# A change to a kernel

A Trainium2 kernel in Tile for eight cores. Each change is traced through the code before it is run; then its result is given, and at the end why.

## The inputs

From the reference program:

~~~python
kernel_name = 'mk_xattn_ffn_d1_seqx_r8_e41e6f'
~~~

The reference program's inputs, by name, type and shape, before any split over the cores:

~~~text
x: bfloat16 [32, 64, 256]
ctx_2048: bfloat16 [32, 64, 256]
L0_ffn_gate_kernel: bfloat16 [256, 8]
L0_ffn_w0_kernel: bfloat16 [8, 256, 512]
L0_ffn_w1_kernel: bfloat16 [8, 256, 512]
L0_ffn_wo_kernel: bfloat16 [8, 512, 256]
~~~

## The kernel

This version passes the check below.

~~~python
import numpy as np
from concourse import mybir, bass
ACT = mybir.ActivationFunctionType
ALU = mybir.AluOpType
BF = mybir.dt.bfloat16
F32 = mybir.dt.float32
I32 = mybir.dt.int32
NE, D, M = 8, 256, 512
NT, NH, C = 2, 16, 64
NWARM = 8
def input_shard_spec():
    m = ("core_a", "core_b", "hbm")
    return {"x": (m, None, None), "ctx_2048": (m, None, None)}
def _consts():
    p = np.arange(128)
    ident = np.eye(128)
    tri = (p[:, None] < p[None, :]).astype(np.float32) - 256.0 * np.eye(128)
    hm = (p[:, None] // 8 == np.arange(NH)[None, :]).astype(np.float32)
    iota = np.broadcast_to(np.arange(C) - 256.0, (128, C))
    ones = np.full((128, 128), 1.0 / D)
    return hm, np.concatenate([ident, tri, iota, ones], axis=1)
def kernel(tc, ins, outs):
    nc = tc.nc
    x, ctx = ins["x"], ins["ctx_2048"]
    gate, w0, w1, wo = (ins["L0_ffn_" + n + "_kernel"] for n in ("gate", "w0", "w1", "wo"))
    out = outs[0]
    import ml_dtypes
    hm_np, k_np = _consts()
    kd = nc.inline_tensor(k_np.astype(ml_dtypes.bfloat16), name="kconst")
    hd = nc.inline_tensor(hm_np.astype(np.float32), name="kheads")
    KW = k_np.shape[1]
    ENG = mybir.EngineType
    with tc.tile_pool(name="cst", bufs=1) as cst, tc.tile_pool(name="wts", bufs=1) as wts, \
            tc.tile_pool(name="act", bufs=1) as act, tc.tile_pool(name="pt", bufs=4) as ptp, \
            tc.tile_pool(name="ps", bufs=3, space=bass.MemoryType.PSUM) as ps, \
            tc.tile_pool(name="po", bufs=1, space=bass.MemoryType.PSUM) as po, \
            tc.tile_pool(name="pm", bufs=1, space=bass.MemoryType.PSUM) as pm:
        xs = act.tile([128, NT, 256], BF, name="xs")
        cs = act.tile([128, NT, 256], BF, name="cs")
        kc = cst.tile([128, KW], BF, name="kc")
        hm = cst.tile([128, NH], F32, name="hm")
        gb = wts.tile([128, 2, NE], BF, name="gb")
        xv = x[:, :, :].flatten_outer_dims().rearrange("(t p) d -> p t d", t=NT)
        cv = ctx[:, :, :].flatten_outer_dims().rearrange("(t p) d -> p t d", t=NT)
        nc.sync.dma_start(out=xs[:, 0], in_=xv[:, 0])
        nc.scalar.dma_start(out=cs[:], in_=cv)
        nc.sync.dma_start(out=hm[:], in_=hd[:, :])
        nc.sync.dma_start(out=xs[:, 1], in_=xv[:, 1])
        nc.sync.dma_start(out=kc[:], in_=kd[:, :])
        nc.sync.dma_start(out=gb[:], in_=gate[:, :].rearrange("(k p) e -> p k e", p=128))
        ident, tri = kc[:, 0:128], kc[:, 128:256]
        iota, ones = kc[:, 256:256 + C], kc[:, 256 + C:384 + C]
        w0s, w1s, wos = [], [], []
        for e in range(NE):
            a = wts.tile([128, 2, M], BF, name=f"w0_{e}")
            b = wts.tile([128, 2, M], BF, name=f"w1_{e}")
            c = wts.tile([128, 4, D], BF, name=f"wo_{e}")
            nc.sync.dma_start(out=a[:], in_=w0[e].rearrange("(k p) m -> p k m", p=128))
            nc.sync.dma_start(out=b[:], in_=w1[e].rearrange("(k p) m -> p k m", p=128))
            nc.sync.dma_start(out=c[:], in_=wo[e].rearrange("(k p) d -> p k d", p=128))
            w0s.append(a), w1s.append(b), wos.append(c)
        warm = cst.tile([128, 512], BF, name="warm")
        e0 = cst.tile([128, 2], F32, name="e0")
        eps = cst.tile([128, 1], F32, name="eps")
        q = act.tile([128, NT, 256], BF, name="q")
        kms = [[act.tile([128, 256], BF, name=f"km{t}_{h}") for h in range(NH)] for t in range(NT)]
        vT = [act.tile([128, 2, NH, 9], BF, name=f"vT{t}") for t in range(NT)]
        xT = [act.tile([128, 2, 128], BF, name=f"xT{t}") for t in range(NT)]
        gh = wts.tile([128, 2, NE], BF, name="gh")
        gl = wts.tile([128, 2, NE], BF, name="gl")
        mv = [act.tile([128, 2], F32, name=f"mv{t}") for t in range(NT)]
        rs = [act.tile([128, 1], F32, name=f"rs{t}") for t in range(NT)]
        x1 = [act.tile([128, 256], F32, name=f"x1_{t}") for t in range(NT)]
        xg = [[act.tile([128, NE, C], BF, name=f"xg{t}{c}") for c in range(2)] for t in range(NT)]
        DT = [act.tile([128, 4, 128], BF, name=f"DT{t}") for t in range(NT)]
        mine = [act.tile([128, 256], BF, name=f"mine{t}") for t in range(NT)]
        every = [act.tile([128, 8, 256], BF, name=f"every{t}") for t in range(NT)]
        V, A, G, PE = nc.vector, nc.scalar, nc.gpsimd, nc.tensor
        def stats(src, dst, tag):
            st = act.tile([128, 6], F32, name="st" + tag)
            V.bn_stats(st[:], src)
            yield
            V.bn_aggr(dst, st[:])
        def rsqrt_steps(dst, var, tag):
            v = act.tile([128, 1], F32, name="v" + tag)
            y = act.tile([128, 1], F32, name="y" + tag)
            z = act.tile([128, 1], F32, name="z" + tag)
            a = act.tile([128, 1], F32, name="a" + tag)
            b = act.tile([128, 1], F32, name="b" + tag)
            V.tensor_scalar(v[:], var, 1e-5, 256.0, ALU.add, ALU.mult)
            yield
            V.tensor_scalar(y[:].bitcast(I32), v[:].bitcast(I32), -0.5, float(0x5F3759DF), ALU.mult, ALU.add)
            yield
            V.scalar_tensor_tensor(a[:], y[:], v[:], y[:], ALU.mult, ALU.mult)
            yield
            V.scalar_tensor_tensor(z[:], a[:], -3.0, y[:], ALU.add, ALU.mult)
            yield
            V.scalar_tensor_tensor(b[:], z[:], v[:], z[:], ALU.mult, ALU.mult)
            yield
            V.scalar_tensor_tensor(dst, b[:], -12.0, z[:], ALU.add, ALU.mult)
        def mkq(t):
            V.tensor_scalar(q[:, t], xs[:, t], mv[t][:, 0:1], rs[t][:], ALU.subtract, ALU.mult)
        def mkkm(t, h, eng=V):
            eng.tensor_scalar_mul(kms[t][h][:], cs[:, t, :], hm[:, h:h + 1])
        def mkT(src, tag):
            tp = (pm if tag == "m" else po).tile([128, NT, 2, 128], BF, name="tp", tag=tag)
            for t in range(NT):
                for c in range(2):
                    PE.transpose(tp[:, t, c, :], src[:, t, c * 128:(c + 1) * 128], ident)
            return tp
        def cpv(tp, t):
            V.tensor_copy(vT[t][:, :, :, 0:8], tp[:, t].rearrange("p c (h e) -> p c h e", e=8))
        def mkgate():
            gm = pm.tile([128, NE], F32, name="gm", tag="m")
            gf = wts.tile([128, 2, NE], F32, name="gf")
            for c in range(2):
                PE.matmul(gm[:], ones, gb[:, c, :], start=c == 0, stop=c == 1)
            V.tensor_tensor(gf[:], gb[:], gm[:].unsqueeze(1).broadcast_to([128, 2, NE]), ALU.subtract)
            V.tensor_copy(gh[:], gf[:])
            V.tensor_tensor(gl[:], gf[:], gh[:], ALU.subtract)
        class Chain:
            def __init__(self, t, ops):
                self.t, self.ops = t, ops
                self.it = self.run()
            def step(self, n=1):
                for _ in range(n):
                    next(self.it, None)
            def run(self):
                t, ops = self.t, self.ops
                rc = act.tile([128, 2, NH], F32, name=f"rc{t}")
                on = act.tile([128, 2, NH, 8], BF, name=f"on{t}")
                V.reciprocal(rc[:], ops[:, :, :, 8])
                V.tensor_tensor(on[:], ops[:, :, :, 0:8],
                                rc[:].unsqueeze(3).broadcast_to([128, 2, NH, 8]), ALU.mult)
                onf = on[:].rearrange("p c h e -> p c (h e)")
                yield "on"
                tpo = pm.tile([128, 256], BF, name="tpo", tag="m")
                for mc in range(2):
                    PE.transpose(tpo[:, mc * 128:(mc + 1) * 128], onf[:, mc], ident)
                V.tensor_tensor(x1[t][:], tpo[:], xs[:, t], ALU.add)
                lg = pm.tile([128, NE], F32, name="lg", tag="m")
                k = 0
                for src in (xT[t][:], onf):
                    for c in range(2):
                        for g in (gh, gl):
                            PE.matmul(lg[:], src[:, c, :], g[:, c, :], start=k == 0, stop=k == 7)
                            k += 1
                L = act.tile([128, NE], F32, name=f"L{t}")
                mx = act.tile([128, 8], F32, name=f"mx{t}")
                mask = act.tile([128, NE], BF, name=f"mask{t}")
                mv2 = act.tile([128, 2], F32, name=f"mv2{t}")
                rs2 = act.tile([128, 1], F32, name=f"rs2{t}")
                xh = act.tile([128, 256], BF, name=f"xh{t}")
                sg = stats(x1[t][:], mv2[:], f"h{t}")
                next(sg)
                V.tensor_copy(L[:], lg[:])
                next(sg, None)
                V.max(mx[:], L[:])
                rq = rsqrt_steps(rs2[:], mv2[:, 1:2], f"h{t}")
                next(rq)
                V.tensor_scalar(mask[:], L[:], mx[:, 1:2], None, ALU.is_ge)
                next(rq)
                yield "mask"
                pp = pm.tile([128, NE], F32, name="pp", tag="m")
                PE.matmul(pp[:], tri, mask[:], start=True, stop=True)
                next(rq)
                next(rq)
                Dm = act.tile([128, NE, C], BF, name=f"D{t}")
                V.tensor_tensor(Dm[:], iota.unsqueeze(1).broadcast_to([128, NE, C]),
                                pp[:].unsqueeze(2).broadcast_to([128, NE, C]), ALU.is_equal)
                next(rq)
                next(rq, None)
                V.tensor_scalar(xh[:], x1[t][:], mv2[:, 0:1], rs2[:], ALU.subtract, ALU.mult)
                dd = act.tile([128, 1], F32, name=f"dd{t}")
                V.scalar_tensor_tensor(dd[:], mx[:, 0:1], mx[:, 1:2], rs2[:], ALU.subtract, ALU.mult)
                yield "xh"
                xp = ps.tile([128, 2, NE, C], F32, name="xp", tag="s")
                for c in range(2):
                    PE.matmul(xp[:, c].rearrange("p e s -> p (e s)"), xh[:, c * 128:(c + 1) * 128],
                              Dm[:].rearrange("p e s -> p (e s)"), start=True, stop=True)
                if t == 0:
                    V.tensor_copy(xg[t][0][:], xp[:, 0])
                else:
                    A.copy(xg[t][0][:], xp[:, 0])
                V.tensor_copy(xg[t][1][:], xp[:, 1])
                yield "xg"
                th = act.tile([128, 1], F32, name=f"th{t}")
                A.activation(th[:], dd[:], ACT.Tanh, scale=0.5)
                c2 = act.tile([128, 1], F32, name=f"c2{t}")
                cw = act.tile([128, NE], F32, name=f"cw{t}")
                V.tensor_scalar(c2[:], th[:], -0.5, 0.5, ALU.mult, ALU.add)
                V.tensor_scalar(cw[:], L[:], mx[:, 0:1], th[:], ALU.is_ge, ALU.mult)
                cwb = act.tile([128, NE], BF, name=f"cwb{t}")
                V.tensor_scalar(cwb[:], cw[:], c2[:], None, ALU.add)
                Dw = act.tile([128, NE, C], BF, name=f"Dw{t}")
                V.tensor_tensor(Dw[:], Dm[:], cwb[:].unsqueeze(2).broadcast_to([128, NE, C]), ALU.mult)
                yield "dw"
                dt_ = pm.tile([128, 4, 128], BF, name="dt_", tag="m")
                for k in range(4):
                    PE.transpose(dt_[:, k], Dw[:, 2 * k:2 * k + 2, :].rearrange("p e s -> p (e s)"), ident)
                A.copy(DT[t][:], dt_[:])
                yield "dt"
        class Moe:
            def __init__(self, t):
                self.t = t
                self.hp, self.its = {}, {}
                self.ysb = [act.tile([128, 256], BF, name=f"ysb{t}{k}") for k in range(4)]
                self.acc = None
            def h(self, k, mcs=range(4)):
                t = self.t
                if k not in self.hp:
                    self.hp[k] = ps.tile([128, 2, 4, 2, C], F32, name="hp", tag="s")
                for wi, ws in ((0, w0s), (1, w1s)):
                    for j in range(2):
                        e = 2 * k + j
                        for mc in mcs:
                            for c in range(2):
                                PE.matmul(self.hp[k][:, wi, mc, j, :], ws[e][:, c, mc * 128:(mc + 1) * 128],
                                          xg[t][c][:, e, :], start=c == 0, stop=c == 1)
            def g(self, k, mcs=range(4)):
                lo, hi = mcs[0], mcs[-1] + 1
                if k not in self.its:
                    self.its[k] = [None] * 4
                si = ptp.tile([128, 4, 2, C], BF, name="si")
                it = ptp.tile([128, 4, 2, C], BF, name="it")
                A.activation(si[:, lo:hi], self.hp[k][:, 0, lo:hi], ACT.Silu)
                V.tensor_tensor(it[:, lo:hi], si[:, lo:hi], self.hp[k][:, 1, lo:hi], ALU.mult)
                for mc in mcs:
                    self.its[k][mc] = it
            def y(self, k, mcs=range(4)):
                if mcs[0] == 0:
                    self.yp = ps.tile([128, 256], F32, name="yp", tag="s")
                for mc in mcs:
                    for j in range(2):
                        PE.matmul(self.yp[j * 64:(j + 1) * 64, :], self.its[k][mc][:, mc, j, :],
                                  wos[2 * k + j][:, mc, :], start=mc == 0, stop=mc == 3)
                if mcs[-1] == 3:
                    A.copy(self.ysb[k][:], self.yp[:])
            def s(self, k):
                if self.acc is None:
                    self.acc = po.tile([128, 256], F32, name="acc", tag="o")
                PE.matmul(self.acc[:], DT[self.t][:, k, :], self.ysb[k][:], start=k == 0, stop=k == 3)
            def fin(self):
                V.tensor_tensor(mine[self.t][:], x1[self.t][:], self.acc[:], ALU.add)
        ops_t, pts = {}, {}
        def S(i):
            t, g = divmod(i, 8)
            sp = ps.tile([128, 2, 2, 256], F32, name="sp", tag="s")
            for j in range(2):
                h = 2 * g + j
                for c in range(2):
                    PE.matmul(sp[:, j, c, :], kms[t][h][:, c * 128:(c + 1) * 128], q[:, t, :],
                              start=True, stop=True)
            pt = ptp.tile([128, 2, 2, 256], BF, name="pt")
            A.activation(pt[:], sp[:], ACT.Exp, scale=8.0 ** -0.5)
            pts[i] = pt
        def AV(i):
            t, g = divmod(i, 8)
            if g == 0:
                ops_t[t] = po.tile([128, 2, NH, 9], F32, name="ops", tag="o")
            for j in range(2):
                h = 2 * g + j
                for mc in range(2):
                    for c in range(2):
                        PE.matmul(ops_t[t][:, mc, h, :], pts[i][:, j, c, mc * 128:(mc + 1) * 128],
                                  vT[t][:, c, h, :], start=c == 0, stop=c == 1)
        with tc.collective(replica_groups=[list(range(8))], shared_outs=[e[:] for e in every], sems=2) as cc:
            with tc.manual_schedule(engines={ENG.PE, ENG.Activation, ENG.DVE}):
                V.memset(warm[:], 0.0)
                V.memset(e0[:], 1.0)
                V.memset(eps[:], 1e-5)
                G.memset(vT[0][:], 1.0)
                G.memset(vT[1][:], 1.0)
                A.activation(e0[:, 0:1], e0[:, 1:2], ACT.Sqrt)
                wp = pm.tile([128, 512], F32, name="wp", tag="m")
                for i in range(NWARM):
                    PE.matmul(wp[:], warm[:, 0:128], warm[:], start=True, stop=True)
                s0 = stats(xs[:, 0], mv[0][:], "q0")
                next(s0), next(s0, None)
                A.activation(rs[0][:], mv[0][:, 1:2], ACT.Sqrt, bias=eps[:])
                A.activation(e0[:, 0:1], e0[:, 1:2], ACT.Exp)
                tv = mkT(cs, "m")
                tx = mkT(xs, "o")
                mkkm(0, 0)
                V.reciprocal(rs[0][:], rs[0][:])
                mkkm(0, 1)
                mkq(0)
                s1 = stats(xs[:, 1], mv[1][:], "q1")
                mkkm(0, 2), mkkm(0, 3)
                cpv(tv, 0)
                for h in range(8, 16):
                    mkkm(1, h, G)
                S(0)
                S(1)
                V.tensor_copy(xT[0][:], tx[:, 0])
                V.tensor_copy(xT[1][:], tx[:, 1])
                next(s1)
                mkkm(0, 4)
                next(s1, None)
                mkkm(0, 5)
                cpv(tv, 1)
                r1 = rsqrt_steps(rs[1][:], mv[1][:, 1:2], "q1")
                for h in range(6, 16):
                    mkkm(0, h)
                    next(r1, None)
                mkq(1)
                for i in range(2, 5):
                    S(i)
                    AV(i - 2)
                mkgate()
                for h in range(8):
                    mkkm(1, h)
                for i in range(5, 10):
                    S(i)
                    AV(i - 2)
                c0 = Chain(0, ops_t[0])
                m0, m1 = Moe(0), Moe(1)
                c0.step()
                S(10)
                AV(8)
                S(11)
                c0.step()
                AV(9)
                S(12)
                AV(10)
                c0.step()
                S(13)
                AV(11)
                S(14)
                AV(12)
                c0.step()
                S(15)
                AV(13)
                A.activation(e0[:, 0:1], e0[:, 1:2], ACT.Silu)
                c0.step()
                m0.h(0)
                AV(14)
                AV(15)
                c1 = Chain(1, ops_t[1])
                c1.step()
                m0.h(1)
                m0.g(0)
                c1.step()
                c0.step()
                m0.h(2)
                m0.y(0)
                m0.g(1)
                c1.step()
                m0.h(3)
                m0.y(1)
                m0.s(0)
                c1.step()
                m0.g(2)
                m0.y(2)
                m0.s(1)
                m0.g(3)
                c1.step()
                m1.h(0)
                m0.y(3)
                m0.s(2)
                c1.step()
                m1.g(0)
                m1.h(1)
                m0.s(3)
                m0.fin()
                m1.g(1)
                m1.y(0)
                m1.h(2)
                m1.g(2)
                m1.y(1)
                m1.s(0)
                m1.h(3, [0, 1])
                m1.g(3, [0, 1])
                m1.h(3, [2, 3])
                m1.g(3, [2, 3])
                m1.y(2)
                m1.s(1)
                m1.y(3, [0, 1])
                m1.s(2)
                m1.y(3, [2, 3])
                m1.s(3)
                m1.fin()
            ov = out[:, :, :].flatten_outer_dims().rearrange("(r t p) d -> p t r d", t=NT, p=128)
            for t in range(NT):
                cc.remote_dma_broadcast_einops(every[t][:], mine[t][:], remote_sem=cc.sems[t],
                                               repeat="R P F -> S P R F")
            for t in range(NT):
                cc.wait_inc(cc.sems[t], 16, acquire=[every[t][:]])
                nc.sync.dma_start(out=ov[:, t], in_=every[t][:])
~~~

## The check

Each version is built for the chip and then run in the instruction-level simulator with its race detector on. The run must end, and the outputs must be finite and agree with the reference within bounds. A version can fail by a data race, a semaphore race, a deadlock, NaN or inf, wrong values, a read of memory that it has not written, or a refusal by the build. The simulator fills memory that was never written with NaN and refuses most reads of bytes that still belong to an earlier tile. Tile gives a tile its slot at its first write; tiles of one tag take their slots in the order in which the code first writes them, while other ready work may be reordered; a deadlock over slots is found when the kernel is built.

## Change 1, to the kernel above

~~~diff
--- before.py
+++ after.py
@@ -70,7 +70,7 @@
         gl = wts.tile([128, 2, NE], BF, name="gl")
         mv = [act.tile([128, 2], F32, name=f"mv{t}") for t in range(NT)]
         rs = [act.tile([128, 1], F32, name=f"rs{t}") for t in range(NT)]
-        x1 = [act.tile([128, 256], F32, name=f"x1_{t}") for t in range(NT)]
+        x1 = act.tile([128, 256], F32, name="x1_0")
         xg = [[act.tile([128, NE, C], BF, name=f"xg{t}{c}") for c in range(2)] for t in range(NT)]
         DT = [act.tile([128, 4, 128], BF, name=f"DT{t}") for t in range(NT)]
         mine = [act.tile([128, 256], BF, name=f"mine{t}") for t in range(NT)]
@@ -121,127 +121,166 @@
         class Chain:
             def __init__(self, t, ops):
                 self.t, self.ops = t, ops
-                self.it = self.run()
-            def step(self, n=1):
-                for _ in range(n):
-                    next(self.it, None)
-            def run(self):
+            def norm(self):
                 t, ops = self.t, self.ops
                 rc = act.tile([128, 2, NH], F32, name=f"rc{t}")
                 on = act.tile([128, 2, NH, 8], BF, name=f"on{t}")
                 V.reciprocal(rc[:], ops[:, :, :, 8])
                 V.tensor_tensor(on[:], ops[:, :, :, 0:8],
                                 rc[:].unsqueeze(3).broadcast_to([128, 2, NH, 8]), ALU.mult)
-                onf = on[:].rearrange("p c h e -> p c (h e)")
-                yield "on"
-                tpo = pm.tile([128, 256], BF, name="tpo", tag="m")
+                self.onf = on[:].rearrange("p c h e -> p c (h e)")
+            def resid(self):
+                t = self.t
+                if t == 1:
+                    self.acc = po.tile([128, 256], F32, name="acc1", tag="o")
+                    tgt = self.acc
+                else:
+                    tgt = pm.tile([128, 256], F32, name="xps", tag="m")
                 for mc in range(2):
-                    PE.transpose(tpo[:, mc * 128:(mc + 1) * 128], onf[:, mc], ident)
-                V.tensor_tensor(x1[t][:], tpo[:], xs[:, t], ALU.add)
-                lg = pm.tile([128, NE], F32, name="lg", tag="m")
+                    o = tgt[:, mc * 128:(mc + 1) * 128]
+                    PE.matmul(o, xT[t][:, mc], ident, start=mc == 0, stop=False, skip_group_check=True)
+                    PE.matmul(o, self.onf[:, mc], ident, start=False, stop=True, skip_group_check=True)
+                if t == 0:
+                    V.tensor_copy(x1[:], tgt[:])
+                    self.x1 = x1[:]
+                else:
+                    self.x1 = tgt[:]
+            def logit(self):
+                t = self.t
+                self.lg = pm.tile([128, NE], F32, name="lg", tag="m")
                 k = 0
-                for src in (xT[t][:], onf):
+                for src in (xT[t][:], self.onf):
                     for c in range(2):
                         for g in (gh, gl):
-                            PE.matmul(lg[:], src[:, c, :], g[:, c, :], start=k == 0, stop=k == 7)
+                            PE.matmul(self.lg[:], src[:, c, :], g[:, c, :], start=k == 0, stop=k == 7)
                             k += 1
-                L = act.tile([128, NE], F32, name=f"L{t}")
-                mx = act.tile([128, 8], F32, name=f"mx{t}")
-                mask = act.tile([128, NE], BF, name=f"mask{t}")
-                mv2 = act.tile([128, 2], F32, name=f"mv2{t}")
-                rs2 = act.tile([128, 1], F32, name=f"rs2{t}")
-                xh = act.tile([128, 256], BF, name=f"xh{t}")
-                sg = stats(x1[t][:], mv2[:], f"h{t}")
+            def top2(self):
+                t = self.t
+                self.L = act.tile([128, NE], F32, name=f"L{t}")
+                self.mx = act.tile([128, 8], F32, name=f"mx{t}")
+                self.mask = act.tile([128, NE], BF, name=f"mask{t}")
+                self.mv2 = act.tile([128, 2], F32, name=f"mv2{t}")
+                self.rs2 = act.tile([128, 1], F32, name=f"rs2{t}")
+                sg = stats(self.x1, self.mv2[:], f"h{t}")
                 next(sg)
-                V.tensor_copy(L[:], lg[:])
+                V.tensor_copy(self.L[:], self.lg[:])
                 next(sg, None)
-                V.max(mx[:], L[:])
-                rq = rsqrt_steps(rs2[:], mv2[:, 1:2], f"h{t}")
-                next(rq)
-                V.tensor_scalar(mask[:], L[:], mx[:, 1:2], None, ALU.is_ge)
-                next(rq)
-                yield "mask"
-                pp = pm.tile([128, NE], F32, name="pp", tag="m")
-                PE.matmul(pp[:], tri, mask[:], start=True, stop=True)
-                next(rq)
-                next(rq)
-                Dm = act.tile([128, NE, C], BF, name=f"D{t}")
-                V.tensor_tensor(Dm[:], iota.unsqueeze(1).broadcast_to([128, NE, C]),
-                                pp[:].unsqueeze(2).broadcast_to([128, NE, C]), ALU.is_equal)
-                next(rq)
-                next(rq, None)
-                V.tensor_scalar(xh[:], x1[t][:], mv2[:, 0:1], rs2[:], ALU.subtract, ALU.mult)
-                dd = act.tile([128, 1], F32, name=f"dd{t}")
-                V.scalar_tensor_tensor(dd[:], mx[:, 0:1], mx[:, 1:2], rs2[:], ALU.subtract, ALU.mult)
-                yield "xh"
+                V.max(self.mx[:], self.L[:])
+                self.rq = rsqrt_steps(self.rs2[:], self.mv2[:, 1:2], f"h{t}")
+                next(self.rq)
+                V.tensor_scalar(self.mask[:], self.L[:], self.mx[:, 1:2], None, ALU.is_ge)
+                next(self.rq)
+            def rank(self):
+                self.pp = pm.tile([128, NE], F32, name="pp", tag="m")
+                PE.matmul(self.pp[:], tri, self.mask[:], start=True, stop=True)
+            def onehot(self):
+                t = self.t
+                next(self.rq)
+                self.Dm = act.tile([128, NE, C], BF, name=f"D{t}")
+                V.tensor_tensor(self.Dm[:], iota.unsqueeze(1).broadcast_to([128, NE, C]),
+                                self.pp[:].unsqueeze(2).broadcast_to([128, NE, C]), ALU.is_equal)
+                next(self.rq)
+            def xhat(self):
+                t = self.t
+                next(self.rq)
+                next(self.rq, None)
+                self.xh = act.tile([128, 256], BF, name=f"xh{t}")
+                V.tensor_scalar(self.xh[:], self.x1, self.mv2[:, 0:1], self.rs2[:], ALU.subtract, ALU.mult)
+                self.dd = act.tile([128, 1], F32, name=f"dd{t}")
+                V.scalar_tensor_tensor(self.dd[:], self.mx[:, 0:1], self.mx[:, 1:2], self.rs2[:],
+                                       ALU.subtract, ALU.mult)
+            def gather(self):
+                t = self.t
                 xp = ps.tile([128, 2, NE, C], F32, name="xp", tag="s")
                 for c in range(2):
-                    PE.matmul(xp[:, c].rearrange("p e s -> p (e s)"), xh[:, c * 128:(c + 1) * 128],
-                              Dm[:].rearrange("p e s -> p (e s)"), start=True, stop=True)
+                    PE.matmul(xp[:, c].rearrange("p e s -> p (e s)"), self.xh[:, c * 128:(c + 1) * 128],
+                              self.Dm[:].rearrange("p e s -> p (e s)"), start=True, stop=True)
                 if t == 0:
                     V.tensor_copy(xg[t][0][:], xp[:, 0])
                 else:
                     A.copy(xg[t][0][:], xp[:, 0])
                 V.tensor_copy(xg[t][1][:], xp[:, 1])
-                yield "xg"
+            def weight(self):
+                t = self.t
                 th = act.tile([128, 1], F32, name=f"th{t}")
-                A.activation(th[:], dd[:], ACT.Tanh, scale=0.5)
+                A.activation(th[:], self.dd[:], ACT.Tanh, scale=0.5)
+                self.th = th
+            def weight2(self):
+                t, th = self.t, self.th
                 c2 = act.tile([128, 1], F32, name=f"c2{t}")
                 cw = act.tile([128, NE], F32, name=f"cw{t}")
                 V.tensor_scalar(c2[:], th[:], -0.5, 0.5, ALU.mult, ALU.add)
-                V.tensor_scalar(cw[:], L[:], mx[:, 0:1], th[:], ALU.is_ge, ALU.mult)
+                V.tensor_scalar(cw[:], self.L[:], self.mx[:, 0:1], th[:], ALU.is_ge, ALU.mult)
                 cwb = act.tile([128, NE], BF, name=f"cwb{t}")
                 V.tensor_scalar(cwb[:], cw[:], c2[:], None, ALU.add)
-                Dw = act.tile([128, NE, C], BF, name=f"Dw{t}")
-                V.tensor_tensor(Dw[:], Dm[:], cwb[:].unsqueeze(2).broadcast_to([128, NE, C]), ALU.mult)
-                yield "dw"
+                self.Dw = act.tile([128, NE, C], BF, name=f"Dw{t}")
+                V.tensor_tensor(self.Dw[:], self.Dm[:], cwb[:].unsqueeze(2).broadcast_to([128, NE, C]), ALU.mult)
+            def dtr(self):
+                t = self.t
                 dt_ = pm.tile([128, 4, 128], BF, name="dt_", tag="m")
                 for k in range(4):
-                    PE.transpose(dt_[:, k], Dw[:, 2 * k:2 * k + 2, :].rearrange("p e s -> p (e s)"), ident)
+                    PE.transpose(dt_[:, k], self.Dw[:, 2 * k:2 * k + 2, :].rearrange("p e s -> p (e s)"), ident)
                 A.copy(DT[t][:], dt_[:])
-                yield "dt"
         class Moe:
             def __init__(self, t):
                 self.t = t
                 self.hp, self.its = {}, {}
                 self.ysb = [act.tile([128, 256], BF, name=f"ysb{t}{k}") for k in range(4)]
-                self.acc = None
-            def h(self, k, mcs=range(4)):
+                self.acc = self.post = None
+            def h(self, k, hs=(0, 1)):
                 t = self.t
                 if k not in self.hp:
-                    self.hp[k] = ps.tile([128, 2, 4, 2, C], F32, name="hp", tag="s")
-                for wi, ws in ((0, w0s), (1, w1s)):
-                    for j in range(2):
-                        e = 2 * k + j
-                        for mc in mcs:
-                            for c in range(2):
-                                PE.matmul(self.hp[k][:, wi, mc, j, :], ws[e][:, c, mc * 128:(mc + 1) * 128],
-                                          xg[t][c][:, e, :], start=c == 0, stop=c == 1)
-            def g(self, k, mcs=range(4)):
-                lo, hi = mcs[0], mcs[-1] + 1
-                if k not in self.its:
-                    self.its[k] = [None] * 4
-                si = ptp.tile([128, 4, 2, C], BF, name="si")
-                it = ptp.tile([128, 4, 2, C], BF, name="it")
-                A.activation(si[:, lo:hi], self.hp[k][:, 0, lo:hi], ACT.Silu)
-                V.tensor_tensor(it[:, lo:hi], si[:, lo:hi], self.hp[k][:, 1, lo:hi], ALU.mult)
-                for mc in mcs:
-                    self.its[k][mc] = it
-            def y(self, k, mcs=range(4)):
-                if mcs[0] == 0:
-                    self.yp = ps.tile([128, 256], F32, name="yp", tag="s")
-                for mc in mcs:
-                    for j in range(2):
-                        PE.matmul(self.yp[j * 64:(j + 1) * 64, :], self.its[k][mc][:, mc, j, :],
-                                  wos[2 * k + j][:, mc, :], start=mc == 0, stop=mc == 3)
-                if mcs[-1] == 3:
-                    A.copy(self.ysb[k][:], self.yp[:])
+                    self.hp[k] = ps.tile([128, 2, 2, 2, 2, C], F32, name="hp", tag="s")
+                for b in hs:
+                    for wi, ws in ((0, w0s), (1, w1s)):
+                        for j in range(2):
+                            e = 2 * k + j
+                            for mm in range(2):
+                                mc = 2 * b + mm
+                                for c in range(2):
+                                    PE.matmul(self.hp[k][:, b, wi, mm, j, :], ws[e][:, c, mc * 128:(mc + 1) * 128],
+                                              xg[t][c][:, e, :], start=c == 0, stop=c == 1)
+            def gs(self, k, hs=(0, 1)):
+                self.its.setdefault(k, {})
+                si = ptp.tile([128, 2, 2, 2, C], BF, name="si")
+                lo, hi = hs[0], hs[-1] + 1
+                A.activation(si[:, lo:hi], self.hp[k][:, lo:hi, 0], ACT.Silu)
+                for b in hs:
+                    self.its[k][b] = (si, None)
+            def gm(self, k, hs=(0, 1)):
+                si = self.its[k][hs[0]][0]
+                it = ptp.tile([128, 2, 2, 2, C], BF, name="it")
+                lo, hi = hs[0], hs[-1] + 1
+                V.tensor_tensor(it[:, lo:hi], si[:, lo:hi], self.hp[k][:, lo:hi, 1], ALU.mult)
+                for b in hs:
+                    self.its[k][b] = (si, it)
+            def g(self, k, hs=(0, 1)):
+                self.gs(k, hs)
+                self.gm(k, hs)
+            def y(self, k, hs=(0, 1)):
+                if self.post is None:
+                    self.post = ps.tile([128, 2, 512], F32, name="post", tag="s")
+                yp = self.post[:, 0, 0:256]
+                for b in hs:
+                    for mm in range(2):
+                        mc = 2 * b + mm
+                        for j in range(2):
+                            PE.matmul(yp[j * 64:(j + 1) * 64, :], self.its[k][b][1][:, b, mm, j, :],
+                                      wos[2 * k + j][:, mc, :], start=mc == 0, stop=mc == 3)
+                if hs[-1] == 1:
+                    A.copy(self.ysb[k][:], yp)
             def s(self, k):
+                first = False
                 if self.acc is None:
-                    self.acc = po.tile([128, 256], F32, name="acc", tag="o")
-                PE.matmul(self.acc[:], DT[self.t][:, k, :], self.ysb[k][:], start=k == 0, stop=k == 3)
+                    first = True
+                    self.acc = self.post[:, 1, 0:256] if self.t == 0 else ch1.acc[:]
+                PE.matmul(self.acc, DT[self.t][:, k, :], self.ysb[k][:], start=first and self.t == 0, stop=k == 3,
+                          skip_group_check=True)
             def fin(self):
-                V.tensor_tensor(mine[self.t][:], x1[self.t][:], self.acc[:], ALU.add)
+                if self.t == 0:
+                    V.tensor_tensor(mine[0][:], x1[:], self.acc, ALU.add)
+                else:
+                    V.tensor_copy(mine[1][:], self.acc)
         ops_t, pts = {}, {}
         def S(i):
             t, g = divmod(i, 8)
@@ -313,71 +352,86 @@
                 for i in range(5, 10):
                     S(i)
                     AV(i - 2)
-                c0 = Chain(0, ops_t[0])
+                ch0 = Chain(0, ops_t[0])
                 m0, m1 = Moe(0), Moe(1)
-                c0.step()
+                ch0.norm()
                 S(10)
                 AV(8)
+                ch0.resid()
                 S(11)
-                c0.step()
                 AV(9)
+                ch0.logit()
+                ch0.top2()
                 S(12)
+                ch0.rank()
+                ch0.onehot()
                 AV(10)
-                c0.step()
+                ch0.xhat()
                 S(13)
                 AV(11)
                 S(14)
                 AV(12)
-                c0.step()
+                ch0.gather()
+                ch0.weight()
+                ch0.weight2()
                 S(15)
                 AV(13)
                 A.activation(e0[:, 0:1], e0[:, 1:2], ACT.Silu)
-                c0.step()
+                AV(14)
                 m0.h(0)
-                AV(14)
                 AV(15)
-                c1 = Chain(1, ops_t[1])
-                c1.step()
+                ch1 = Chain(1, ops_t[1])
+                ch1.norm()
+                m0.gs(0)
                 m0.h(1)
-                m0.g(0)
-                c1.step()
-                c0.step()
+                ch1.resid()
+                ch1.logit()
                 m0.h(2)
+                m0.gs(1)
+                ch1.top2()
+                m0.gm(0)
+                ch1.rank()
+                ch0.dtr()
                 m0.y(0)
-                m0.g(1)
-                c1.step()
+                ch1.onehot()
+                m0.gm(1)
+                ch1.xhat()
+                m0.gs(2)
                 m0.h(3)
+                m0.s(0)
                 m0.y(1)
-                m0.s(0)
-                c1.step()
-                m0.g(2)
+                m0.gm(2)
+                ch1.gather()
+                m0.gs(3)
+                ch1.weight()
+                m0.s(1)
                 m0.y(2)
-                m0.s(1)
-                m0.g(3)
-                c1.step()
+                m0.gm(3)
+                ch1.weight2()
                 m1.h(0)
+                m0.s(2)
                 m0.y(3)
-                m0.s(2)
-                c1.step()
-                m1.g(0)
-                m1.h(1)
+                m1.gs(0)
+                m1.gm(0)
                 m0.s(3)
                 m0.fin()
+                ch1.dtr()
+                m1.h(1)
                 m1.g(1)
                 m1.y(0)
                 m1.h(2)
                 m1.g(2)
+                m1.s(0)
                 m1.y(1)
-                m1.s(0)
-                m1.h(3, [0, 1])
-                m1.g(3, [0, 1])
-                m1.h(3, [2, 3])
-                m1.g(3, [2, 3])
+                m1.h(3, [0])
+                m1.g(3, [0])
+                m1.h(3, [1])
+                m1.g(3, [1])
+                m1.s(1)
                 m1.y(2)
-                m1.s(1)
-                m1.y(3, [0, 1])
                 m1.s(2)
-                m1.y(3, [2, 3])
+                m1.y(3, [0])
+                m1.y(3, [1])
                 m1.s(3)
                 m1.fin()
             ov = out[:, :, :].flatten_outer_dims().rearrange("(r t p) d -> p t r d", t=NT, p=128)
~~~

### Trace

1. The diff in order.
   - `x1` becomes one SBUF tile; half 1 has none.
   - `Chain` is split into methods. `resid` puts x plus attention in PSUM by matmul: tag "m" for half 0, tag "o" (`acc1`) for half 1.
   - `hp` is reshaped to `[128, 2, 2, 2, 2, C]`; `g` splits into `gs` and `gm`.
   - `yp` and half 0's `acc` move into one `post` tile, tag "s". Half 1 accumulates onto `ch1.acc`.
   - `fin` for half 1 becomes a copy.
   - The call order changes.

2. PSUM space. `post` is 2*512*4 = 4096 bytes, the same as `sp`, so tag "s" stays 3 slots of 2 banks. "m" and "o" take one bank each: 6+1+1 = 8. `xps` and `acc1` are 1 KiB, within a bank.

3. `resid` arithmetic. `xT[t][:, mc]` is [128 features, 128 tokens], and against `ident` it gives tokens by features. `onf[:, mc]` has features on partitions and (h e) tokens on columns, so its product with `ident` is what the old transpose gave. The sum is x + attention in fp32. `xT[t]` is written by `V.tensor_copy(xT[0][:], tx[:, 0])` and its twin long before.

4. Does `start=mc==0` leave columns 128 to 255 adding onto stale data?
   - mc=0, first matmul: start clears the bits and overwrites columns 0..127; the second adds.
   - mc=1: the first has no start. The Trainium skill's PSUM page says a first_mm clears bits over the whole 2 KiB bank in the written quadrants, and M=128 covers all four. Columns 128..255 therefore have clear bits and are overwritten; the second matmul adds.
   - The bank is the tile's own, so no other live tile has a group open there.

5. Half 1 accumulation: `start=first and self.t == 0` is False for every `m1.s(k)`, so k=0..3 all add onto x1 where step 4 set the bits. Between `ch1.resid` and `m1.s(3)` no other tile holds tag "o", so nothing clears them. `stop` has no effect on the bits by that page. `V.tensor_copy(mine[1][:], self.acc)` then reads x1 plus the MoE sum. The readers of pure x1, `stats` and `xhat`, come before `m1.s(0)` in the code, and Tile orders the write after them on the same tile.

6. Half 0: `m0.s(0)` has start=True on `post[:, 1, 0:256]`, byte 2048, the second bank. `y` uses bank 0. Can a start in `y` clear the accumulator? No, because the banks differ. Each `y(k)` restarts bank 0 with mc==0 after `A.copy(self.ysb[k][:], yp)` of the previous k, ordered as a write after read. For j=0 and 1 the outputs are partitions 0..63 and 64..127, separate quadrants.

7. `hp` layout: stride of b is 2*2*2*64*4 = 2048 bytes, one bank. `h(3, [0])` fills bank 0 and `h(3, [1])` bank 1, so a read of the first half by `g(3, [0])` does not share a bank with the second half's writes. Within a bank each 64-column group runs c=0 then c=1 back to back, so a later start only clears bits of finished groups. `gs` reads wi=0 and `gm` wi=1 of that bank; `gm` needs `si`, so ACT and DVE are ordered. `gm` has one PSUM input, which is legal on VectorE.

8. Slots of tag "s", bufs=3, in first-write order: xp0, sp15, hp0, hp1, hp2, post0, hp3, xp1, m1 hp0, m1 hp1, post1, m1 hp2, m1 hp3.
   - post0 at `m0.y(0)`: hp0 is freed by `gm(0)`, earlier.
   - hp3: hp1 is freed by `gm(1)`, earlier.
   - xp1: hp2 is freed by `gm(2)`, earlier.
   - m1 hp0 and hp1: hp3 is freed by `gm(3)`, xp1 by its two copies, both earlier.
   - post1 at `m1.y(0)`: post0 is freed by `m0.fin()`, earlier.
   - m1 hp2 and hp3: freed by `m1.gm(0)` and `m1.g(1)`.
   No cycle appears.

9. Tag "m", bufs=1: xps (read by the x1 copy), lg0 (copied to L), pp0 (read by `onehot`), lg1, pp1, dt_0, dt_1. The call order is `ch1.rank()`, `ch0.dtr()`, `m0.y(0)`, `ch1.onehot()`. So dt_0's first write needs pp1 released, and pp1's only reader comes later in the text. Is that a deadlock?
   - PE stops at `dtr` until `onehot` has run on DVE.
   - DVE before `onehot`: `ch1.top2`, which needs lg1 and acc1, already issued on PE; then `gm(0)`, which needs hp0 and `gs(0)`, both earlier.
   - `onehot` needs pp1, written by `rank` ahead of `dtr`.
   - Nothing DVE or ACT executes before `onehot` depends on `dtr` or `y(0)`; the ACT copy to DT0 merely waits behind them.
   PE stalls, then resumes. It would be a cycle only if the order were forced across engines; `manual_schedule` is given a set of engines, each with its own stream, and the task's slot rule lets ready work on another engine go first.

10. Tag "o": acc1 needs `ops_t[1]` released. Its readers are both in `ch1.norm()`, earlier. `AV(8)` needs `ops_t[0]`, read by `ch0.norm()` earlier. Closed.

11. `ptp` with four slots each for si and it. `gs` calls run at most two ahead of `gm`. In m1, `it` for k=3 is made twice, with k=2 still live: at most three live, since y(0) and y(1) come first. `its[3][0]` and `its[3][1]` each keep their own tile, and `y(3, [b])` reads slice b of the one whose slice b was written.

12. Generators: `rsqrt_steps` needs six advances; `top2` makes two, `onehot` two, `xhat` two, so `rs2` is written before the `xh` and `dd` instructions. Names moved to self: `Dm` before `gather` and `weight2`, `th` before `weight2`, `Dw` before `dtr`, `lg` before `top2`. All are assigned earlier. `ch1` in `Moe.s` is looked up when `m1.s(0)` runs, after its assignment.

13. Data order of `s` and `y`: DT0 from `ch0.dtr` precedes `m0.s(0)`; DT1 precedes `m1.s(0)`. Every `s(k)` follows `y(k)` in both halves. `mine` and the collective's semaphores are untouched.

14. Weighing. No fault is certain on any schedule. The riskiest new access is dt_0 against the pp1 slot (step 9), closed by DVE reaching `ch1.onehot()` without needing anything that PE issues at or behind `dtr`. Next is the unstarted accumulation onto `acc1`, closed by the bits that the `resid` matmuls set after the whole-bank clear of `start=mc==0`. The forecast is that the version passes, with residual doubt on the build's handling of the step 9 order.

Verdict before the run: it passes the check (chance of passing: 80 in 100).

### Result

The version passed the check.

## Why change 1 passed

A near version deadlocked:

~~~text
concourse.bass_interp.DeadlockException: Deadlock detected!
Tile xp_857 (needed by I-858, InstMatmult from kernel.py::196) is waiting for a slot of tag 's' of pool 'ps' (bufs=3); all of that tag's slots are held by hp_727, hp_814, post_790.
If the tiles on a line above must be live at the same time, raise bufs= for their tag or give some of them another tag.
Core 0, ins I-859, InstMatmult from kernel.py::196 deadlocked waiting for instruction I-858, InstMatmult from kernel.py::196 to start in instruction I-859
Core 0, ins I-860, InstTensorCopy from kernel.py::201 deadlocked waiting for instruction I-859, InstMatmult from kernel.py::196 to complete in instruction I-860
[cut]
~~~

From that version to this one:

~~~diff
--- before.py
+++ after.py
@@ -139,6 +139,6 @@
                 for mc in range(2):
                     o = tgt[:, mc * 128:(mc + 1) * 128]
-                    PE.matmul(o, xT[t][:, mc], ident, start=True, stop=False)
-                    PE.matmul(o, self.onf[:, mc], ident, start=False, stop=True)
+                    PE.matmul(o, xT[t][:, mc], ident, start=mc == 0, stop=False, skip_group_check=True)
+                    PE.matmul(o, self.onf[:, mc], ident, start=False, stop=True, skip_group_check=True)
                 if t == 0:
                     V.tensor_copy(x1[:], tgt[:])
@@ -276,5 +276,5 @@
                     self.acc = self.post[:, 1, 0:256] if self.t == 0 else ch1.acc[:]
                 PE.matmul(self.acc, DT[self.t][:, k, :], self.ysb[k][:], start=first and self.t == 0, stop=k == 3,
-                          skip_group_check=self.t == 1)
+                          skip_group_check=True)
             def fin(self):
                 if self.t == 0:
@@ -401,6 +401,6 @@
                 m0.s(0)
                 m0.y(1)
+                m0.gm(2)
                 ch1.gather()
-                m0.gm(2)
                 m0.gs(3)
                 ch1.weight()
~~~

The tightest place is tag "s" with `bufs=3` while half 1's `xp` is first written. At that point the tag's earlier tiles still in use are half 0's `hp` for k=2 and k=3 and `post`. `post` stays held until `m0.fin()`, and `hp` for k=3 until `m0.gm(3)`, both later. Only `hp` for k=2 can free a slot, and its last reader is the `V.tensor_tensor` in `m0.gm(2)`. In the passing order `m0.gm(2)` stands before `ch1.gather()`, so DVE can finish that read before it meets its own copy out of `xp`.

The near version had the two calls swapped. Its message says `xp_857` waits for a slot held by `hp_727`, `hp_814` and `post_790`. I-860, an InstTensorCopy, waits for I-859, which waits for I-858, which needs that slot. By its line number I-860 is the copy on ACT, `A.copy(xg[t][0][:], xp[:, 0])`. The printed chain is cut; the code closes it. For half 1 `ch1.gather()` has one DVE copy, `V.tensor_copy(xg[t][1][:], xp[:, 1])`. It stood ahead of the multiply of `m0.gm(2)`, and DVE inside `manual_schedule` keeps the written order, so the release was queued behind an instruction that waited for `xp`. The deciding rule comes from the code order and the message: inside `manual_schedule`, a slot's last reader must not stand behind, on the same ordered engine, an instruction that waits for that slot.

On a chip. No chip run of this version is shown, and a pass in the simulator leaves that open.

The trace in hindsight. The forecast was right. Step 8 decided it: its line for `xp1`, hp2 freed by `gm(2)` earlier, is exactly the order that the near version reversed. The slot order and the 6+1+1 banks recount correctly. The pass settles for the checker the doubt in step 9: the PE wait of dt_0 behind `ch1.onehot()` does not close a cycle. It also shows that accumulating half 1 onto `acc1` gives accepted values in the simulator.

To carry over. When calls are reordered in a manually scheduled kernel, list the tiles of each full tag at every first write, and check that the last reader of one of them comes before, on its own engine, any instruction that waits for the new tile.
